# Faster start-up and tail for the two-half feature network: split first step, tensor-engine warm-up, clamps on Pool, first dense layer spread over four column groups

A Trainium2 kernel in raw Bass, reviewed for correctness before it was run.

## The reference

~~~python
import numpy as np
import jax
import jax.numpy as jnp
def _softmax(x, axis=-1):
    return jax.nn.softmax(x, axis=axis)
def _gelu(x):
    return jax.nn.gelu(x, approximate=True)
def _silu(x):
    return jax.nn.silu(x)
def _sigmoid(x):
    return jax.nn.sigmoid(x)
def _layernorm(x, axis=-1, eps=1e-05):
    m = jnp.mean(x, axis=axis, keepdims=True)
    v = jnp.var(x, axis=axis, keepdims=True)
    return (x - m) / jnp.sqrt(v + eps)
def _scatter_add(tgt, idx, src, axis=0):
    return tgt.at[idx].add(src)
def _segment_sum(src, seg, n):
    return jax.ops.segment_sum(src, seg, n)
kernel_name = 'mk_rec_standalone_d1_rec_r8_2b2dd8'
def setup_inputs(seed: int=0):
    np.random.seed(seed)
    _w = jnp.asarray
    def _rec_inputs():
        import jax
        import jax.numpy as jnp
        _rk = jax.random.key(seed)
        r_features = jax.random.uniform(jax.random.fold_in(_rk, 1), (1024, 2, 5128), jnp.float32, 0.0, 1)
        r_stm = 0.00782532 + 1.00527 * jax.random.normal(jax.random.fold_in(_rk, 2), (1024, 2, 1), jnp.float32)
        return (r_features, r_stm)
    r_features, r_stm = _rec_inputs()
    def _L0_rec_setup():
        import jax, jax.numpy as jnp
        import numpy as np
        B, P, NUM_FEATURES, M = (512, 2, 5128, 512)
        key = jax.random.key(seed)
        ks = jax.random.split(key, 8)
        return {'features': jax.random.uniform(ks[0], (B, P, NUM_FEATURES), dtype=jnp.float32), 'stm': jax.random.normal(ks[1], (B, P, 1), dtype=jnp.float32), 'W_ft': jax.random.normal(ks[2], (M, NUM_FEATURES), dtype=jnp.float32) * 0.01, 'b_ft': jax.random.normal(ks[3], (M,), dtype=jnp.float32) * 0.01, 'W1': jax.random.normal(ks[4], (32, 2 * M), dtype=jnp.float32) * 0.05, 'b1': jax.random.normal(ks[5], (32,), dtype=jnp.float32) * 0.05, 'W2': jax.random.normal(ks[6], (1, 32), dtype=jnp.float32) * 0.1, 'b2': jax.random.normal(ks[7], (1,), dtype=jnp.float32) * 0.1}
    _L0_rec_all = _L0_rec_setup()
    _L0_rec_in = {k: v for k, v in _L0_rec_all.items() if k in ('W_ft', 'b_ft', 'W1', 'b1', 'W2', 'b2')}
    del _L0_rec_all
    return {'r_features': r_features, 'r_stm': r_stm, 'L0_rec_W_ft': _L0_rec_in['W_ft'], 'L0_rec_b_ft': _L0_rec_in['b_ft'], 'L0_rec_W1': _L0_rec_in['W1'], 'L0_rec_b1': _L0_rec_in['b1'], 'L0_rec_W2': _L0_rec_in['W2'], 'L0_rec_b2': _L0_rec_in['b2']}
def reference(r_features, r_stm, L0_rec_W_ft, L0_rec_b_ft, L0_rec_W1, L0_rec_b1, L0_rec_W2, L0_rec_b2):
    import jax
    import jax.numpy as jnp
    def _L0_rec_ref(features, stm, W_ft, b_ft, W1, b1, W2, b2):
        import jax, jax.numpy as jnp
        import numpy as np
        B, P, NUM_FEATURES, M = (512, 2, 5128, 512)
        w = jnp.einsum('bpf,mf->bpm', features, W_ft) + b_ft
        accumulator = stm * w
        l1_x = jnp.clip(accumulator, 0.0, 1.0).reshape(features.shape[0], -1)
        l2_x = jnp.clip(l1_x @ W1.T + b1, 0.0, 1.0)
        return l2_x @ W2.T + b2
    y = _L0_rec_ref(r_features, r_stm, L0_rec_W_ft, L0_rec_b_ft, L0_rec_W1, L0_rec_b1, L0_rec_W2, L0_rec_b2)
    return y
_drawn_inputs = setup_inputs
def setup_inputs(seed=0):
    import zlib
    import numpy as np
    out = dict(_drawn_inputs(seed))
    spreads = {}
    factors = {'L0_rec_b_ft': 2.797}
    for name, (base, spread) in spreads.items():
        noise = np.random.default_rng([zlib.crc32(name.encode()), seed]).standard_normal(out[name].shape)
        drawn = base * np.exp(spread * noise) if base else spread * noise
        out[name] = jnp.asarray(drawn.astype(out[name].dtype))
    for name, factor in factors.items():
        out[name] = (out[name] * factor).astype(out[name].dtype)
    return out
~~~

## The kernel before

This version passed the check below.

~~~python
from contextlib import ExitStack
import concourse.bass as bass
from concourse import mybir
F32 = mybir.dt.float32
F32R = mybir.dt.float32r
ALU = mybir.AluOpType
ACT = mybir.ActivationFunctionType
P = 128
BANK = 512
SLOTS = 4
def feature_net(nc, x_t, w_t, stm, b_ft, w1_t, b1, w2_t, b2, out):
    HALVES, F, ROWS = x_t.shape
    M = w_t.shape[1]
    PERSP = ROWS // BANK
    UT = M // P
    STEPS = F // P
    REST = F - STEPS * P
    GROUPS = STEPS // SLOTS
    L1 = w1_t.shape[1]
    KT1 = PERSP * UT
    assert STEPS % SLOTS == 0 and GROUPS >= 3 and 0 < REST <= 32 and PERSP * UT == 8
    x_rows = x_t.rearrange("h f r -> (h f) r")
    ctx = ExitStack()
    with ctx:
        def sb(name, shape, dt=F32):
            return ctx.enter_context(nc.sbuf_tensor(name, shape, dt))
        def sem(name):
            return ctx.enter_context(nc.semaphore(name))
        x_raw = sb("x_raw", [P, SLOTS, ROWS])
        w_raw = sb("w_raw", [P, SLOTS, M])
        x_hi = sb("x_hi", [P, SLOTS, ROWS], F32R)
        x_lo = sb("x_lo", [P, SLOTS, ROWS], F32R)
        w_hi = sb("w_hi", [P, SLOTS, M], F32R)
        w_lo = sb("w_lo", [P, SLOTS, M], F32R)
        xr_raw = sb("xr_raw", [P, HALVES, ROWS])
        wr_raw = sb("wr_raw", [P, M])
        xr = sb("xr", [P, HALVES, ROWS], F32R)
        wr = sb("wr", [P, M], F32R)
        stm_all = sb("stm_all", [P, HALVES, PERSP, BANK])
        b_ft_col = sb("b_ft_col", [P, UT])
        act = sb("act", [P, HALVES, PERSP, UT, BANK])
        w1_sb = sb("w1_sb", [P, KT1, L1])
        b1_col = sb("b1_col", [L1, 1])
        w2_sb = sb("w2_sb", [L1, 1])
        b2_sb = sb("b2_sb", [1, 1])
        hid = sb("hid", [L1, HALVES, BANK])
        res = sb("res", [1, HALVES * BANK])
        sums = ctx.enter_context(nc.psum_tensor("sums", [P, UT, PERSP, BANK], F32))
        x_loaded = [sem(f"x_loaded{j}") for j in range(SLOTS)]
        w_loaded = [sem(f"w_loaded{j}") for j in range(SLOTS)]
        x_hi_ready = sem("x_hi_ready")
        w_hi_ready = sem("w_hi_ready")
        x_lo_ready = sem("x_lo_ready")
        w_lo_ready = sem("w_lo_ready")
        step_done = sem("step_done")
        sums_full = sem("sums_full")
        sums_free = sem("sums_free")
        act_ready = sem("act_ready")
        rest_zeroed = sem("rest_zeroed")
        rest_loaded = sem("rest_loaded")
        rest_hi = sem("rest_hi")
        rest_ready = sem("rest_ready")
        const_loaded = sem("const_loaded")
        head_loaded = sem("head_loaded")
        l1_full = sem("l1_full")
        l1_relu = sem("l1_relu")
        hid_ready = sem("hid_ready")
        l2_full = sem("l2_full")
        res_ready = sem("res_ready")
        stored = sem("stored")
        HEAD_DMAS = 4
        CONST_DMAS = 2
        def uses(step, j):
            return (step - j) * (16 // SLOTS) + 16
        def all_steps(eng, one_step):
            for half in range(HALVES):
                base = half * STEPS
                for j in range(SLOTS):
                    one_step(half, base, j, True, False)
                with eng.Fori(1, GROUPS - 1) as g:
                    for j in range(SLOTS):
                        one_step(half, base + g * SLOTS, j, False, False)
                for j in range(SLOTS):
                    one_step(half, base + STEPS - SLOTS, j, False, True)
        block = ctx.enter_context(nc.Block())
        @block.sync
        def _(sp):
            def load(half, s0, j, first, last):
                s = s0 + j
                reused = half > 0 or not first
                if reused:
                    sp.wait_ge(w_lo_ready, s - SLOTS + 1)
                sp.dma_start(w_raw[:, j, :], w_t[bass.ds((s - half * STEPS) * P, P), :])\
                    .then_inc(w_loaded[j], 16)
                if reused:
                    sp.wait_ge(x_lo_ready, s - SLOTS + 1)
                sp.dma_start(x_raw[:, j, :], x_rows[bass.ds(s * P + half * REST, P), :])\
                    .then_inc(x_loaded[j], 16)
            all_steps(sp, load)
            sp.wait_ge(res_ready, HALVES)
            sp.dma_start(out.rearrange("(a n) -> a n", a=1), res[:, :]).then_inc(stored, 16)
            sp.wait_ge(stored, 16)
        @block.gpsimd
        def _(pool):
            pool.memset(xr_raw[:, :, :], 0.0).then_inc(rest_zeroed, 1)
            pool.memset(wr_raw[:, :], 0.0).then_inc(rest_zeroed, 1)
            pool.wait_ge(x_loaded[1], 16)
            pool.wait_ge(rest_zeroed, 2)
            for q in range(0, P, 32):
                pool.dma_start(xr_raw[q:q + REST, :, :],
                               x_t[:, STEPS * P:F, :].rearrange("h f r -> f h r")).then_inc(rest_loaded, 16)
                pool.dma_start(wr_raw[q:q + REST, :], w_t[STEPS * P:F, :]).then_inc(rest_loaded, 16)
            pool.dma_start(stm_all[:, :, :, :].rearrange("p h c n -> p (h c n)"),
                           stm.rearrange("(a n) -> a n", a=1).broadcast_to([P, HALVES * ROWS]))\
                .then_inc(const_loaded, 16)
            pool.dma_start(b_ft_col[:, :], b_ft).then_inc(const_loaded, 16)
            pool.dma_start(w1_sb[:, :, :], w1_t.rearrange("(k p) o -> p k o", p=P)).then_inc(head_loaded, 16)
            pool.dma_start(b1_col[:, :], b1).then_inc(head_loaded, 16)
            pool.dma_start(w2_sb[:, :], w2_t).then_inc(head_loaded, 16)
            pool.dma_start(b2_sb[:, :], b2).then_inc(head_loaded, 16)
        @block.scalar
        def _(sc):
            def split_hi(half, s0, j, first, last):
                s = s0 + j
                if half > 0 or not first:
                    sc.wait_ge(step_done, s - SLOTS + 1)
                sc.wait_ge(w_loaded[j], uses(s, j))
                nc.scalar.activation(w_hi[:, j, :], w_raw[:, j, :], ACT.Copy).then_inc(w_hi_ready, 1)
                sc.wait_ge(x_loaded[j], uses(s, j))
                nc.scalar.activation(x_hi[:, j, :], x_raw[:, j, :], ACT.Copy).then_inc(x_hi_ready, 1)
                if half == 0 and first and j == SLOTS - 1:
                    sc.wait_ge(rest_loaded, 16 * 8)
                    nc.scalar.activation(xr[:, :, :], xr_raw[:, :, :], ACT.Copy).then_inc(rest_hi, 1)
                    nc.scalar.activation(wr[:, :], wr_raw[:, :], ACT.Copy).then_inc(rest_hi, 1)
            all_steps(sc, split_hi)
        @block.vector
        def _(dve):
            def drain(half):
                dve.wait_ge(const_loaded, 16 * CONST_DMAS)
                for m in range(UT):
                    n = half * UT + m + 1
                    if m < UT - 1:
                        dve.wait_ge(sums_full, half * (UT - 1) + m + 1)
                    else:
                        dve.wait_ge(step_done, (half + 1) * STEPS)
                    for c in range(PERSP):
                        out_of_banks = nc.vector.scalar_tensor_tensor(
                            out=act[:, half, c, m, :], in0=sums[:, m, c, :],
                            scalar=b_ft_col[:, m:m + 1], in1=stm_all[:, half, c, :],
                            op0=ALU.add, op1=ALU.mult)
                    out_of_banks.then_inc(sums_free, 1)
                    dve.wait_ge(sums_free, n)
                    nc.vector.tensor_scalar(act[:, half, :, m, :], act[:, half, :, m, :],
                                            0.0, 1.0, ALU.max, ALU.min).then_inc(act_ready, 1)
            def split_lo(half, s0, j, first, last):
                s = s0 + j
                if half > 0 and first and j == SLOTS - 1:
                    drain(half - 1)
                dve.wait_ge(w_hi_ready, s + 1)
                nc.vector.tensor_tensor(w_lo[:, j, :], w_raw[:, j, :], w_hi[:, j, :].bitcast(F32),
                                        ALU.subtract).then_inc(w_lo_ready, 1)
                dve.wait_ge(x_hi_ready, s + 1)
                nc.vector.tensor_tensor(x_lo[:, j, :], x_raw[:, j, :], x_hi[:, j, :].bitcast(F32),
                                        ALU.subtract).then_inc(x_lo_ready, 1)
                if half == 0 and first and j == SLOTS - 1:
                    dve.wait_ge(rest_hi, 2)
                    for q in (32, 96):
                        nc.vector.tensor_tensor(xr[q:q + 32, :, :], xr_raw[q:q + 32, :, :],
                                                xr[q:q + 32, :, :].bitcast(F32), ALU.subtract)\
                            .then_inc(rest_ready, 1)
                    nc.vector.tensor_tensor(wr[64:P, :], wr_raw[64:P, :], wr[64:P, :].bitcast(F32),
                                            ALU.subtract).then_inc(rest_ready, 1)
            all_steps(dve, split_lo)
            drain(HALVES - 1)
            dve.wait_ge(head_loaded, 16 * HEAD_DMAS)
            for h in range(HALVES):
                dve.wait_ge(l1_full, h + 1)
                nc.vector.tensor_scalar(hid[:, h, :], sums[0:L1, 0, h, :], b1_col[:, 0:1], 0.0,
                                        ALU.add, ALU.max).then_inc(l1_relu, 1)
                dve.wait_ge(l1_relu, h + 1)
                nc.vector.tensor_scalar(hid[:, h, :], hid[:, h, :], 1.0, None, ALU.min).then_inc(hid_ready, 1)
            for h in range(HALVES):
                dve.wait_ge(l2_full, h + 1)
                nc.vector.tensor_scalar(res[:, h * BANK:(h + 1) * BANK], sums[0:1, 1, h, :],
                                        b2_sb[:, 0:1], None, ALU.add).then_inc(res_ready, 1)
        @block.tensor
        def _(pe):
            def products(half, s0, j, first, last):
                s = s0 + j
                start = first and j == 0
                closing = last and j == SLOTS - 1
                if closing:
                    if half == 0:
                        pe.wait_ge(rest_ready, 3)
                    for m in range(UT):
                        for c in range(PERSP):
                            nc.tensor.matmul(sums[:, m, c, :], wr[:, m * P:(m + 1) * P],
                                             xr[:, half, c * BANK:(c + 1) * BANK], start=False, stop=False)
                pe.wait_ge(w_hi_ready, s + 1)
                pe.wait_ge(x_hi_ready, s + 1)
                for m in range(UT):
                    units = slice(m * P, (m + 1) * P)
                    if start and half > 0:
                        pe.wait_ge(sums_free, (half - 1) * UT + m + 1)
                    for c in range(PERSP):
                        nc.tensor.matmul(sums[:, m, c, :], w_hi[:, j, units],
                                         x_hi[:, j, c * BANK:(c + 1) * BANK], start=start, stop=False)
                    if m == 0:
                        pe.wait_ge(w_lo_ready, s + 1)
                        pe.wait_ge(x_lo_ready, s + 1)
                    for c in range(PERSP):
                        nc.tensor.matmul(sums[:, m, c, :], w_hi[:, j, units],
                                         x_lo[:, j, c * BANK:(c + 1) * BANK], start=False, stop=False)
                    for c in range(PERSP):
                        mm = nc.tensor.matmul(sums[:, m, c, :], w_lo[:, j, units],
                                              x_hi[:, j, c * BANK:(c + 1) * BANK], start=False, stop=closing)
                    if m == UT - 1:
                        mm.then_inc(step_done, 1)
                    elif closing:
                        mm.then_inc(sums_full, 1)
            all_steps(pe, products)
            pe.wait_ge(head_loaded, 16 * HEAD_DMAS)
            pe.wait_ge(sums_free, (HALVES - 1) * UT + 1)
            for h in range(HALVES):
                for m in range(UT):
                    pe.wait_ge(act_ready, h * UT + m + 1)
                    for c in range(PERSP):
                        mm = nc.tensor.matmul(sums[0:L1, 0, h, :], w1_sb[:, c * UT + m, :],
                                              act[:, h, c, m, :], start=(m == 0 and c == 0),
                                              stop=(m == UT - 1 and c == PERSP - 1))
                mm.then_inc(l1_full, 1)
            for h in range(HALVES):
                pe.wait_ge(hid_ready, h + 1)
                nc.tensor.matmul(sums[0:1, 1, h, :], w2_sb[:, :], hid[:, h, :], start=True, stop=True)\
                    .then_inc(l2_full, 1)
def kernel(**inputs):
    import numpy as np
    import concourse.bacc as bacc
    from concourse.bass_utils import run_bass_kernel_spmd
    arr = {k: np.asarray(v) for k, v in inputs.items()}
    x = arr["r_features"]
    B, PERSP, F = x.shape
    HALVES = 2
    half = B // HALVES
    x_t = np.ascontiguousarray(x.reshape(HALVES, half, PERSP, F).transpose(0, 3, 2, 1))
    laid_out = {
        "x_t": x_t.reshape(HALVES, F, PERSP * half),
        "w_t": np.ascontiguousarray(arr["L0_rec_W_ft"].T),
        "stm": np.ascontiguousarray(
            arr["r_stm"].reshape(HALVES, half, PERSP).transpose(0, 2, 1)).reshape(-1),
        "b_ft": np.ascontiguousarray(arr["L0_rec_b_ft"].reshape(-1, 128).T),
        "w1_t": np.ascontiguousarray(arr["L0_rec_W1"].T),
        "b1": arr["L0_rec_b1"].reshape(-1, 1),
        "w2_t": np.ascontiguousarray(arr["L0_rec_W2"].T),
        "b2": arr["L0_rec_b2"].reshape(1, 1),
    }
    nc = bacc.Bacc("TRN2", target_bir_lowering=False, num_devices=1)
    args = [nc.dram_tensor(k, a.shape, mybir.dt.from_np(a.dtype), kind="ExternalInput").ap()
            for k, a in laid_out.items()]
    out = nc.dram_tensor("out", (B,), F32, kind="ExternalOutput").ap()
    feature_net(nc, *args, out)
    r = run_bass_kernel_spmd(nc, [laid_out], core_ids=[0])
    return r.results[0]["out"].reshape(B, 1)
~~~

## The change

The change shortens both ends of the kernel. The first contraction step is loaded, split and multiplied in pieces, so the tensor engine starts after one weight block and half of the rows, with dummy bf16 matmuls before it to warm its clock. At the tail, the activation clamps move to Pool except for the last tile. The 32-unit layer accumulates in four 32-partition groups of a bank, ScalarE evacuates them with the bias, and a 0/1 matrix `add_up` sums the groups.

~~~diff
--- before.py
+++ after.py
@@ -5,8 +5,9 @@
 F32R = mybir.dt.float32r
 ALU = mybir.AluOpType
 ACT = mybir.ActivationFunctionType
 P = 128
+WARM_UP = 8
 BANK = 512
 SLOTS = 4
 def feature_net(nc, x_t, w_t, stm, b_ft, w1_t, b1, w2_t, b2, out):
     HALVES, F, ROWS = x_t.shape
@@ -39,9 +40,12 @@
         stm_all = sb("stm_all", [P, HALVES, PERSP, BANK])
         b_ft_col = sb("b_ft_col", [P, UT])
         act = sb("act", [P, HALVES, PERSP, UT, BANK])
         w1_sb = sb("w1_sb", [P, KT1, L1])
-        b1_col = sb("b1_col", [L1, 1])
+        b1_col = sb("b1_col", [P, 1])
+        add_up = sb("add_up", [P, L1])
+        part = sb("part", [P, HALVES, BANK])
+        idle = sb("idle", [P, BANK], mybir.dt.bfloat16)
         w2_sb = sb("w2_sb", [L1, 1])
         b2_sb = sb("b2_sb", [1, 1])
         hid = sb("hid", [L1, HALVES, BANK])
         res = sb("res", [1, HALVES * BANK])
@@ -55,24 +59,31 @@
         step_done = sem("step_done")
         sums_full = sem("sums_full")
         sums_free = sem("sums_free")
         act_ready = sem("act_ready")
+        last_ready = sem("last_ready")
+        idle_zeroed = sem("idle_zeroed")
+        first_loaded = [sem(f"first_loaded{n}") for n in range(4)]
+        first_hi = sem("first_hi")
+        first_lo = sem("first_lo")
+        add_up_built = sem("add_up_built")
         rest_zeroed = sem("rest_zeroed")
         rest_loaded = sem("rest_loaded")
         rest_hi = sem("rest_hi")
         rest_ready = sem("rest_ready")
         const_loaded = sem("const_loaded")
         head_loaded = sem("head_loaded")
         l1_full = sem("l1_full")
-        l1_relu = sem("l1_relu")
+        part_ready = sem("part_ready")
+        l1_summed = sem("l1_summed")
         hid_ready = sem("hid_ready")
         l2_full = sem("l2_full")
         res_ready = sem("res_ready")
         stored = sem("stored")
         HEAD_DMAS = 4
         CONST_DMAS = 2
         def uses(step, j):
-            return (step - j) * (16 // SLOTS) + 16
+            return (step - j) * (16 // SLOTS) + (16 if j > 0 else 0)
         def all_steps(eng, one_step):
             for half in range(HALVES):
                 base = half * STEPS
                 for j in range(SLOTS):
@@ -84,10 +95,17 @@
                     one_step(half, base + STEPS - SLOTS, j, False, True)
         block = ctx.enter_context(nc.Block())
         @block.sync
         def _(sp):
+            sp.dma_start(w_raw[:, 0, 0:P], w_t[0:P, 0:P]).then_inc(first_loaded[0], 16)
+            for c in range(PERSP):
+                sp.dma_start(x_raw[:, 0, c * BANK:(c + 1) * BANK],
+                             x_rows[0:P, c * BANK:(c + 1) * BANK]).then_inc(first_loaded[1 + c], 16)
+            sp.dma_start(w_raw[:, 0, P:M], w_t[0:P, P:M]).then_inc(first_loaded[3], 16)
             def load(half, s0, j, first, last):
                 s = s0 + j
+                if half == 0 and first and j == 0:
+                    return
                 reused = half > 0 or not first
                 if reused:
                     sp.wait_ge(w_lo_ready, s - SLOTS + 1)
                 sp.dma_start(w_raw[:, j, :], w_t[bass.ds((s - half * STEPS) * P, P), :])\
@@ -101,12 +119,19 @@
             sp.dma_start(out.rearrange("(a n) -> a n", a=1), res[:, :]).then_inc(stored, 16)
             sp.wait_ge(stored, 16)
         @block.gpsimd
         def _(pool):
+            pool.memset(add_up[:, :], 0.0).then_inc(add_up_built, 1)
+            pool.memset(b1_col[:, :], 0.0).then_inc(rest_zeroed, 1)
+            for g in range(P // L1):
+                pool.wait_ge(add_up_built, g + 1)
+                pool.affine_select(out=add_up[:, :], in_=add_up[:, :], compare_op=ALU.not_equal, fill=1.0,
+                                   base=-L1 * g, pattern=[[-1, L1]], channel_multiplier=1)\
+                    .then_inc(add_up_built, 1)
             pool.memset(xr_raw[:, :, :], 0.0).then_inc(rest_zeroed, 1)
             pool.memset(wr_raw[:, :], 0.0).then_inc(rest_zeroed, 1)
             pool.wait_ge(x_loaded[1], 16)
-            pool.wait_ge(rest_zeroed, 2)
+            pool.wait_ge(rest_zeroed, 3)
             for q in range(0, P, 32):
                 pool.dma_start(xr_raw[q:q + REST, :, :],
                                x_t[:, STEPS * P:F, :].rearrange("h f r -> f h r")).then_inc(rest_loaded, 16)
                 pool.dma_start(wr_raw[q:q + REST, :], w_t[STEPS * P:F, :]).then_inc(rest_loaded, 16)
@@ -114,15 +139,32 @@
                            stm.rearrange("(a n) -> a n", a=1).broadcast_to([P, HALVES * ROWS]))\
                 .then_inc(const_loaded, 16)
             pool.dma_start(b_ft_col[:, :], b_ft).then_inc(const_loaded, 16)
             pool.dma_start(w1_sb[:, :, :], w1_t.rearrange("(k p) o -> p k o", p=P)).then_inc(head_loaded, 16)
-            pool.dma_start(b1_col[:, :], b1).then_inc(head_loaded, 16)
+            pool.dma_start(b1_col[0:L1, :], b1).then_inc(head_loaded, 16)
             pool.dma_start(w2_sb[:, :], w2_t).then_inc(head_loaded, 16)
             pool.dma_start(b2_sb[:, :], b2).then_inc(head_loaded, 16)
+            for n in range(HALVES * UT - 1):
+                half, m = divmod(n, UT)
+                pool.wait_ge(sums_free, n + 1)
+                pool.tensor_scalar(act[:, half, :, m, :], act[:, half, :, m, :],
+                                   0.0, 1.0, ALU.max, ALU.min).then_inc(act_ready, 1)
         @block.scalar
         def _(sc):
             def split_hi(half, s0, j, first, last):
                 s = s0 + j
+                if half == 0 and first and j == 0:
+                    sc.wait_ge(first_loaded[0], 16)
+                    nc.scalar.activation(w_hi[:, 0, 0:P], w_raw[:, 0, 0:P], ACT.Copy).then_inc(first_hi, 1)
+                    sc.wait_ge(first_loaded[1], 16)
+                    nc.scalar.activation(x_hi[:, 0, 0:BANK], x_raw[:, 0, 0:BANK], ACT.Copy)\
+                        .then_inc(first_hi, 1)
+                    sc.wait_ge(first_loaded[2], 16)
+                    nc.scalar.activation(x_hi[:, 0, BANK:ROWS], x_raw[:, 0, BANK:ROWS], ACT.Copy)\
+                        .then_inc(x_hi_ready, 1)
+                    sc.wait_ge(first_loaded[3], 16)
+                    nc.scalar.activation(w_hi[:, 0, P:M], w_raw[:, 0, P:M], ACT.Copy).then_inc(w_hi_ready, 1)
+                    return
                 if half > 0 or not first:
                     sc.wait_ge(step_done, s - SLOTS + 1)
                 sc.wait_ge(w_loaded[j], uses(s, j))
                 nc.scalar.activation(w_hi[:, j, :], w_raw[:, j, :], ACT.Copy).then_inc(w_hi_ready, 1)
@@ -132,8 +174,13 @@
                     sc.wait_ge(rest_loaded, 16 * 8)
                     nc.scalar.activation(xr[:, :, :], xr_raw[:, :, :], ACT.Copy).then_inc(rest_hi, 1)
                     nc.scalar.activation(wr[:, :], wr_raw[:, :], ACT.Copy).then_inc(rest_hi, 1)
             all_steps(sc, split_hi)
+            sc.wait_ge(head_loaded, 16 * HEAD_DMAS)
+            for h in range(HALVES):
+                sc.wait_ge(l1_full, h + 1)
+                nc.scalar.activation(part[:, h, :], sums[:, 0, h, :], ACT.Identity,
+                                     bias=b1_col[:, 0:1]).then_inc(part_ready, 1)
         @block.vector
         def _(dve):
             def drain(half):
                 dve.wait_ge(const_loaded, 16 * CONST_DMAS)
@@ -148,15 +195,33 @@
                             out=act[:, half, c, m, :], in0=sums[:, m, c, :],
                             scalar=b_ft_col[:, m:m + 1], in1=stm_all[:, half, c, :],
                             op0=ALU.add, op1=ALU.mult)
                     out_of_banks.then_inc(sums_free, 1)
-                    dve.wait_ge(sums_free, n)
-                    nc.vector.tensor_scalar(act[:, half, :, m, :], act[:, half, :, m, :],
-                                            0.0, 1.0, ALU.max, ALU.min).then_inc(act_ready, 1)
+                dve.wait_ge(sums_free, n)
+                if half == HALVES - 1:
+                    for c in range(PERSP):
+                        nc.vector.tensor_scalar(act[:, half, c, m, :], act[:, half, c, m, :],
+                                                0.0, 1.0, ALU.max, ALU.min).then_inc(last_ready, 1)
             def split_lo(half, s0, j, first, last):
                 s = s0 + j
                 if half > 0 and first and j == SLOTS - 1:
                     drain(half - 1)
+                if half == 0 and first and j == 0:
+                    dve.wait_ge(first_hi, 1)
+                    nc.vector.tensor_tensor(w_lo[:, 0, 0:P], w_raw[:, 0, 0:P], w_hi[:, 0, 0:P].bitcast(F32),
+                                            ALU.subtract).then_inc(first_lo, 1)
+                    dve.wait_ge(first_hi, 2)
+                    nc.vector.tensor_tensor(x_lo[:, 0, 0:BANK], x_raw[:, 0, 0:BANK],
+                                            x_hi[:, 0, 0:BANK].bitcast(F32), ALU.subtract)\
+                        .then_inc(first_lo, 1)
+                    dve.wait_ge(x_hi_ready, 1)
+                    nc.vector.tensor_tensor(x_lo[:, 0, BANK:ROWS], x_raw[:, 0, BANK:ROWS],
+                                            x_hi[:, 0, BANK:ROWS].bitcast(F32), ALU.subtract)\
+                        .then_inc(x_lo_ready, 1)
+                    dve.wait_ge(w_hi_ready, 1)
+                    nc.vector.tensor_tensor(w_lo[:, 0, P:M], w_raw[:, 0, P:M], w_hi[:, 0, P:M].bitcast(F32),
+                                            ALU.subtract).then_inc(w_lo_ready, 1)
+                    return
                 dve.wait_ge(w_hi_ready, s + 1)
                 nc.vector.tensor_tensor(w_lo[:, j, :], w_raw[:, j, :], w_hi[:, j, :].bitcast(F32),
                                         ALU.subtract).then_inc(w_lo_ready, 1)
                 dve.wait_ge(x_hi_ready, s + 1)
@@ -169,20 +234,19 @@
                                                 xr[q:q + 32, :, :].bitcast(F32), ALU.subtract)\
                             .then_inc(rest_ready, 1)
                     nc.vector.tensor_tensor(wr[64:P, :], wr_raw[64:P, :], wr[64:P, :].bitcast(F32),
                                             ALU.subtract).then_inc(rest_ready, 1)
+            nc.vector.memset(idle[:, :], 0.0).then_inc(idle_zeroed, 1)
             all_steps(dve, split_lo)
             drain(HALVES - 1)
             dve.wait_ge(head_loaded, 16 * HEAD_DMAS)
             for h in range(HALVES):
-                dve.wait_ge(l1_full, h + 1)
-                nc.vector.tensor_scalar(hid[:, h, :], sums[0:L1, 0, h, :], b1_col[:, 0:1], 0.0,
-                                        ALU.add, ALU.max).then_inc(l1_relu, 1)
-                dve.wait_ge(l1_relu, h + 1)
-                nc.vector.tensor_scalar(hid[:, h, :], hid[:, h, :], 1.0, None, ALU.min).then_inc(hid_ready, 1)
+                dve.wait_ge(l1_summed, h + 1)
+                nc.vector.tensor_scalar(hid[:, h, :], sums[0:L1, 1, h, :], 0.0, 1.0,
+                                        ALU.max, ALU.min).then_inc(hid_ready, 1)
             for h in range(HALVES):
                 dve.wait_ge(l2_full, h + 1)
-                nc.vector.tensor_scalar(res[:, h * BANK:(h + 1) * BANK], sums[0:1, 1, h, :],
+                nc.vector.tensor_scalar(res[:, h * BANK:(h + 1) * BANK], sums[0:1, 2, h, :],
                                         b2_sb[:, 0:1], None, ALU.add).then_inc(res_ready, 1)
         @block.tensor
         def _(pe):
             def products(half, s0, j, first, last):
@@ -195,44 +259,68 @@
                     for m in range(UT):
                         for c in range(PERSP):
                             nc.tensor.matmul(sums[:, m, c, :], wr[:, m * P:(m + 1) * P],
                                              xr[:, half, c * BANK:(c + 1) * BANK], start=False, stop=False)
-                pe.wait_ge(w_hi_ready, s + 1)
-                pe.wait_ge(x_hi_ready, s + 1)
+                opening = half == 0 and start
+                if not opening:
+                    pe.wait_ge(w_hi_ready, s + 1)
+                    pe.wait_ge(x_hi_ready, s + 1)
                 for m in range(UT):
                     units = slice(m * P, (m + 1) * P)
                     if start and half > 0:
                         pe.wait_ge(sums_free, (half - 1) * UT + m + 1)
-                    for c in range(PERSP):
+                    if opening and m == 1:
+                        pe.wait_ge(w_hi_ready, 1)
+                    for c in range(PERSP):
+                        if opening and m == 0:
+                            pe.wait_ge(*((first_hi, 2) if c == 0 else (x_hi_ready, 1)))
                         nc.tensor.matmul(sums[:, m, c, :], w_hi[:, j, units],
                                          x_hi[:, j, c * BANK:(c + 1) * BANK], start=start, stop=False)
-                    if m == 0:
+                    if m == 0 and not opening:
                         pe.wait_ge(w_lo_ready, s + 1)
                         pe.wait_ge(x_lo_ready, s + 1)
                     for c in range(PERSP):
+                        if opening and m == 0:
+                            pe.wait_ge(*((first_lo, 2) if c == 0 else (x_lo_ready, 1)))
                         nc.tensor.matmul(sums[:, m, c, :], w_hi[:, j, units],
                                          x_lo[:, j, c * BANK:(c + 1) * BANK], start=False, stop=False)
+                    if opening and m == 1:
+                        pe.wait_ge(w_lo_ready, 1)
                     for c in range(PERSP):
                         mm = nc.tensor.matmul(sums[:, m, c, :], w_lo[:, j, units],
                                               x_hi[:, j, c * BANK:(c + 1) * BANK], start=False, stop=closing)
                     if m == UT - 1:
                         mm.then_inc(step_done, 1)
                     elif closing:
                         mm.then_inc(sums_full, 1)
+            pe.wait_ge(idle_zeroed, 1)
+            for _ in range(WARM_UP):
+                nc.tensor.matmul(sums[:, UT - 1, PERSP - 1, :], idle[:, 0:P], idle[:, :],
+                                 start=True, stop=True)
             all_steps(pe, products)
             pe.wait_ge(head_loaded, 16 * HEAD_DMAS)
             pe.wait_ge(sums_free, (HALVES - 1) * UT + 1)
             for h in range(HALVES):
                 for m in range(UT):
-                    pe.wait_ge(act_ready, h * UT + m + 1)
-                    for c in range(PERSP):
-                        mm = nc.tensor.matmul(sums[0:L1, 0, h, :], w1_sb[:, c * UT + m, :],
-                                              act[:, h, c, m, :], start=(m == 0 and c == 0),
-                                              stop=(m == UT - 1 and c == PERSP - 1))
+                    last_tile = h == HALVES - 1 and m == UT - 1
+                    if not last_tile:
+                        pe.wait_ge(act_ready, h * UT + m + 1)
+                    for c in range(PERSP):
+                        if last_tile:
+                            pe.wait_ge(last_ready, c + 1)
+                        q = (c * 2 + m % 2) * L1
+                        mm = nc.tensor.matmul(sums[q:q + L1, 0, h, :], w1_sb[:, c * UT + m, :],
+                                              act[:, h, c, m, :], start=m < 2, stop=m >= UT - 2)
                 mm.then_inc(l1_full, 1)
+            pe.wait_ge(add_up_built, 1 + P // L1)
+            pe.wait_ge(sums_free, (HALVES - 1) * UT + 3)
+            for h in range(HALVES):
+                pe.wait_ge(part_ready, h + 1)
+                nc.tensor.matmul(sums[0:L1, 1, h, :], add_up[:, :], part[:, h, :], start=True, stop=True)\
+                    .then_inc(l1_summed, 1)
             for h in range(HALVES):
                 pe.wait_ge(hid_ready, h + 1)
-                nc.tensor.matmul(sums[0:1, 1, h, :], w2_sb[:, :], hid[:, h, :], start=True, stop=True)\
+                nc.tensor.matmul(sums[0:1, 2, h, :], w2_sb[:, :], hid[:, h, :], start=True, stop=True)\
                     .then_inc(l2_full, 1)
 def kernel(**inputs):
     import numpy as np
     import concourse.bacc as bacc
~~~

## The check

The check is the build for the chip, then a run in the instruction-level simulator with its race detector on. The run must end, and the outputs must be finite and agree with the reference within bounds. The ways it can end:

A. it passes
B. a data race: two accesses to the same memory (SBUF, PSUM or DRAM) that nothing orders, a PSUM bank conflict among them
C. a semaphore race: a wait that different increments can meet, or an increment or clear that is not ordered with a wait and can change what the wait sees
D. deadlock or hang: instructions wait on each other for ever, whether the build finds the cycle, the simulator stops, or the run times out
E. NaN or inf turns up in an output or on the way
F. wrong values: finite, but they differ from the reference by more than the check allows
G. a read of memory that was never written or still holds another tile's data, or an access out of bounds
H. the build refuses the kernel: no space, an operand or instruction that the hardware rules do not allow, or a check of the builder such as low-precision accumulation
I. the chip stops the program with an error

## The review, before the run

**Slot 0 load counts.** The first slot-0 loads now raise `first_loaded[0..3]`, so `w_loaded[0]` and `x_loaded[0]` first rise at step 4.
- `uses` gives 16 at s=4 and 160 at s=40. Steps 4, 8, …, 40 are ten loads, so this matches.
- For j>0 the old count stands.

**Opening step.**
- ScalarE raises `first_hi` to 1 (weights 0:128) and 2 (rows 0:512), then `x_hi_ready`, then `w_hi_ready`.
- VectorE follows with `first_lo` 1 and 2, `x_lo_ready`, `w_lo_ready`.
- For m=0, PE waits `(first_hi, 2)` or `(x_hi_ready, 1)`, then `(first_lo, 2)` or `(x_lo_ready, 1)`.
- At m=1 it adds `w_hi_ready` 1 and `w_lo_ready` 1 before touching columns 128:512. Every operand is covered.

**Reuse of slot 0.** SP waits `w_lo_ready` ≥ 1 and `x_lo_ready` ≥ 1 for step 4.
- Each is raised by the last VectorE piece of its operand, and VectorE completes in order.
- That piece waited on ScalarE, which waited on all the relevant loads. ScalarE's overwrite of `w_hi` and `x_hi` still waits `step_done`.

**Warm-up.** `idle` is zeroed and awaited. The matmuls write bank 7, which the opening m=3, c=1 matmul later overwrites with `start=True` on the same in-order engine.

**Drain and clamps.**
- `sums_free` reaches 8. Pool waits 1..7 and raises `act_ready` to 7.
- PE waits at most 1·4+2+1 = 7 and takes the eighth tile through `last_ready` 1 and 2.
- The dedented `dve.wait_ge(sums_free, n)` uses the final n (4 or 8), so the last clamp is ordered after its producers.
- Pool's strided `act[:, half, :, m, :]` is disjoint from VectorE's writes for other m.

**First dense layer.** `q = (c * 2 + m % 2) * L1` gives 0, 32, 64, 96, each with exactly two matmuls: m<2 starts and m≥2 stops.
- The Trainium skill's PSUM page says a start clears the written-bits of one bank in only the quadrants written. The four interleaved groups therefore keep their sums.
- All 128 partitions are written before ScalarE reads `sums[:, 0, h, :]`.

**PSUM banks.** Bank index is 2m+c.
- Layer one uses banks 0 and 1 after `sums_free` ≥ 5. The summing matmul uses 2 and 3, and layer two uses 4 and 5, after `sums_free` ≥ 7.
- VectorE may still be draining 6 and 7. ScalarE reads bank 0 after `l1_full` while PE writes bank 1. No bank is shared unordered.

**Constants.**
- `add_up_built` counts 1+4 = 5, matching PE's wait. The four in-place selects are chained by waits and set a one where p = i + 32g.
- `b1_col` is zeroed on 128 rows. `rest_zeroed` ≥ 3 covers all three memsets before the load into 0:32, so the bias is added once.

**Numerics.** The regrouped fp32 sum and `max` 0, `min` 1 on the total match the reference clip. The weight index `c * UT + m` is unchanged, and the output reads bank m=2, where layer two writes.

**Deadlock.** Pool's clamps come after its loads. VectorE's drain depends only on PE and the constants. PE's tail waits on Pool, ScalarE and VectorE. No cycle was found.

**Space.** About 146 KiB per partition, well inside SBUF. PSUM is unchanged at eight banks.

**Least trusted place.** The matmul into `sums[q:q+L1, 0, h, :]` deserves the least trust, above all q = 96. It gives no explicit tile position, uses fp32 operands, and depends on the builder accepting column group 96 and the simulator keeping written-bits per quadrant. The Trainium skill's TensorE page lists 96 as a legal start and takes the column tile from the output's start partition, which supports the code.

A 74%, B 4%, C 3%, D 2%, E 1%, F 4%, G 2%, H 9%, I 1%.

Forecast: A

## The result

The version passed the check.

## Which parts matter

Each of these was run through the same check:

- the change without its part at lines 105 to 125 (from `pool.memset(xr_raw[:, :, :], 0.0).then_inc(rest_zeroed, 1)`) of the kernel before: was refused by the build ("AssertionError: in_.size() = 32, out.size() = 128 in_.shape = (32, 1), out.shape = (128, 1) /   line 325, in kernel: feature_net(nc, *args, out) /   line 121, in feature_net: @block.gpsimd")
- the change without its part at lines 136 to 159 (from `@block.vector`) of the kernel before: deadlocked ("DeadlockException: Deadlock detected! / simulate(): machine quiescent with 49 timeline(s) still parked — deadlock: /   core 0 I-1474: parked on DeviceAcquire { device: Engine { engine: Pool, component: WAIT_STAGE }, role: OTHER, parts: DeviceParts { mask: 65535, mode: 0 } }")
- the change without its part at lines 205 to 234 (from `for c in range(PERSP):`) of the kernel before: read memory that it had not written, or went out of bounds ("RuntimeError: Attempt to read data for sbuf tensor w_hi (id: 10) accessed memory that's uninitialized")

## Why

**The opening step.** This is where the order changed most. `opening` skips PE's usual `w_hi_ready` and `x_hi_ready` waits, so the narrower waits inside the loops must replace them.
- For m=0 the first product waits `first_hi` ≥ 2 for rows 0:512 and `x_hi_ready` ≥ 1 for the rest.
- The low products wait `first_lo` ≥ 2 and `x_lo_ready` ≥ 1.
- At m=1, `pe.wait_ge(w_hi_ready, 1)` and `pe.wait_ge(w_lo_ready, 1)` cover columns 128:512.

The run without the PE part from `for c in range(PERSP):` bears on the waits before the first product. It keeps `if not opening:` but loses the replacement waits, and it fails on uninitialised `w_hi`. The old `w_lo_ready` and `x_lo_ready` waits come back in that run, so it does not test the new low waits; it also loses the warm-up and PE's new tail.

**The producer side.** PE's wait on `first_lo` stands in the opening step, and VectorE's opening branch is its only producer. The run without the part from `@block.vector` loses that branch, and also loses ScalarE's evacuation and the new clamps.
- In code order PE reaches `(first_lo, 2)` before its first `step_done`. VectorE's drain of half 0 comes later and needs `sums_full`, so `sums_free` never rises. Pool's first `pool.wait_ge(sums_free, n + 1)` comes after its loads and stays parked.
- The tool reported a deadlock and named a Pool timeline among 49. That PE's wait is the root is a reading of the code. The message does not name PE. `part_ready` and `last_ready` lose their producers in this run too, so PE would have stopped in the tail in any case, and the run does not isolate `first_lo`.

**Counts for slot 0.** The split loads raise `first_loaded`, so `w_loaded[0]` and `x_loaded[0]` start one load later. `(16 if j > 0 else 0)` makes step 4 wait for 16. Keeping the old `+ 16` would ask for 32 after one load, while the next load into the slot waits on that split. This would stall (not run).

**The clamps.** Pool clamps tiles 0 to 6 after `sums_free` 1 to 7 and raises `act_ready` to 7. PE asks for at most 7 and takes the eighth tile through `last_ready` 1 and 2. VectorE clamps that tile after `dve.wait_ge(sums_free, n)` with n = 8. Had PE kept waiting on `act_ready` for the eighth tile, it would have waited for 8, which nobody raises (not run).

**The four partition groups.** `q = (c * 2 + m % 2) * L1` gives 0, 32, 64 and 96. Each group gets one matmul with `start=m < 2` and one without. A start clears the bank's written-bits only in the quadrants it writes, so with L1 exactly one quadrant the interleaved groups do not clear one another's bits. Keeping the old `start=(m == 0 and c == 0)` would have left three groups adding onto the feature sums, whose written-bits would still be set (not run).

**The bias.** `b1_col` now has 128 rows because ScalarE reads it for all partitions. Rows 32 to 127 are zeroed, so the bias enters the sum once. The load must name 32 rows. The run without the Pool part brings back the full-column load, and the build refuses it: 32 elements into 128. That run stops there, so it says nothing about `add_up`, `rest_zeroed` ≥ 3, Pool's clamps or ScalarE's opening branch, which were removed with it.

**Banks.** Layer one writes banks 0 and 1 after `sums_free` ≥ 5. The summing matmul writes 2 and 3, and the last layer writes 4 and 5. By then PE has passed `last_ready` ≥ 2, which follows the whole drain. The race detector found nothing in the complete version.

**Not settled.** No run isolates the group placement, the warm-up, the `uses` change or the `add_up` selects. The pass shows that they work together. No timing is printed, so whether the change is faster is unknown.

## On a chip

The pass shows neither speed nor that the chip keeps the four interleaved groups of a bank apart; for the latter, the Trainium skill's PSUM page reports measured per-quadrant clearing on trn2, which agrees with the code. Whether the eight zero matmuls warm the clock, and how far Pool's clamps and VectorE hold each other up, rests on nothing run here.

## The review in hindsight

The forecast was right. The deciding step was the opening trace, which matched each PE wait to its producer and ended "Every operand is covered." Two runs with parts left out bear on that ground, though each loses other parts too: without PE's replacement waits `w_hi` is read unwritten, and the run that loses VectorE's branch along with the producers of `part_ready` and `last_ready` deadlocks.

The count of `sums_free` against `act_ready` (7) and `last_ready` (2) was also done with numbers.

The place named as least trusted, q = 96, was accepted by the build and gave values within bounds. No run tests it alone.

One real looseness: "VectorE may still be draining 6 and 7" was set beside the summing matmul and layer two. In PE's program order those come after the last tile's `last_ready` ≥ 2, which VectorE raises only once all banks are drained, so the overlap is possible only during layer one. The conclusion is unaffected. The bias check covered the new row count and named the load into 0:32; it did not say that the build depends on the `b1_col[0:L1, :]` slice.

## What to carry to other kernels

When a first step is split into pieces and its general waits are skipped, match every replacement wait to a producer and every operand slice to a wait: here losing the consumer side gave an unwritten read, and a run that lost the producer side, with other producers, deadlocked. When a tile grows to more partitions, recheck every DMA that fills it and what writes the new rows: here the build refused a load of 32 elements into 128. For accumulation groups interleaved in one PSUM bank on trn2 that each begin with a start of their own, check that each group owns whole 32-partition quadrants and that its first matmul there starts the sum.
